# Sync-queue order of weight loads, residual store and adjacency loads at the boundary between the two layers of a raw-Bass graph-attention kernel

A Trainium2 kernel in raw Bass, reviewed for correctness before it was run.

## The reference

~~~python
import numpy as np
import jax
import jax.numpy as jnp
def _softmax(x, axis=-1):
    return jax.nn.softmax(x, axis=axis)
def _gelu(x):
    return jax.nn.gelu(x, approximate=True)
def _silu(x):
    return jax.nn.silu(x)
def _sigmoid(x):
    return jax.nn.sigmoid(x)
def _layernorm(x, axis=-1, eps=1e-05):
    m = jnp.mean(x, axis=axis, keepdims=True)
    v = jnp.var(x, axis=axis, keepdims=True)
    return (x - m) / jnp.sqrt(v + eps)
def _scatter_add(tgt, idx, src, axis=0):
    return tgt.at[idx].add(src)
def _segment_sum(src, seg, n):
    return jax.ops.segment_sum(src, seg, n)
kernel_name = 'mk_adj_resnorm_d2_adj_r2_e02530'
def setup_inputs(seed: int=0):
    np.random.seed(seed)
    _w = jnp.asarray
    def _rec_inputs():
        import jax
        import jax.numpy as jnp
        _gk = jax.random.key(seed)
        x = -0.0001538 + 1 * jax.random.normal(jax.random.fold_in(_gk, 1), (16, 512, 384), jnp.float32)
        _w = (1.0 + jnp.arange(512, dtype=jnp.float32)) ** (-0.5)
        _w = _w / _w.mean()
        _pij = jnp.clip(0.0078125 * _w[:, None] * _w[None, :], 0.0, 1.0)
        _a = jax.random.uniform(jax.random.fold_in(_gk, 2), (16, 512, 512)) < _pij
        _a = jnp.logical_or(_a, jnp.swapaxes(_a, -1, -2))
        _a = jnp.logical_or(_a, jnp.eye(512, dtype=bool))
        _af = _a.astype(jnp.float32)
        _af = _af * jax.random.uniform(jax.random.fold_in(_gk, 3), (16, 512, 512), jnp.float32, 0.05, 4.42607)
        adj = _af
        return (x, adj)
    x, adj = _rec_inputs()
    def _L0_gnn_setup():
        import jax, jax.numpy as jnp
        import numpy as np
        NUM_HEADS = 12
        HIDDEN = 384
        HEAD = HIDDEN // NUM_HEADS
        B, N = (16, 256)
        key = jax.random.key(seed)
        ks = jax.random.split(key, 9)
        s = 0.02
        return {'x': jax.random.normal(ks[0], (B, N, HIDDEN), jnp.float32), 'spatial_encoding': jax.random.normal(ks[1], (B, N, N), jnp.float32), 'edge_encoding': jax.random.normal(ks[2], (B, N, N), jnp.float32), 'Wq': jax.random.normal(ks[3], (HIDDEN, HIDDEN), jnp.float32) * s, 'Wk': jax.random.normal(ks[4], (HIDDEN, HIDDEN), jnp.float32) * s, 'Wv': jax.random.normal(ks[5], (HIDDEN, HIDDEN), jnp.float32) * s, 'bv': jax.random.normal(ks[6], (HIDDEN,), jnp.float32) * s, 'Wo': jax.random.normal(ks[7], (HIDDEN, HIDDEN), jnp.float32) * s, 'bo': jax.random.normal(ks[8], (HIDDEN,), jnp.float32) * s}
    _L0_gnn_all = _L0_gnn_setup()
    _L0_gnn_in = {k: v for k, v in _L0_gnn_all.items() if k in ('Wq', 'Wk', 'Wv', 'bv', 'Wo', 'bo')}
    del _L0_gnn_all
    def _L1_gnn_setup():
        import jax, jax.numpy as jnp
        import numpy as np
        B, N, D, H = (8, 512, 384, 12)
        HD = D // H
        def _split_heads(x):
            b, n, _ = x.shape
            return x.reshape(b, n, H, HD).transpose(0, 2, 1, 3)
        key = jax.random.key(seed)
        ks = jax.random.split(key, 10)
        input_graph = jax.random.normal(ks[0], (B, N, D), dtype=jnp.float32)
        u = jax.random.uniform(ks[1], (B, N, N), dtype=jnp.float32)
        keep = jax.random.uniform(ks[2], (B, N, N)) < 0.15
        adj = jnp.where(keep, u, 0.0)
        s = 1.0 / np.sqrt(D)
        Wq = jax.random.normal(ks[3], (D, D), dtype=jnp.float32) * s
        bq = jnp.zeros((D,), dtype=jnp.float32)
        Wk = jax.random.normal(ks[4], (D, D), dtype=jnp.float32) * s
        bk = jnp.zeros((D,), dtype=jnp.float32)
        Wv = jax.random.normal(ks[5], (D, D), dtype=jnp.float32) * s
        bv = jnp.zeros((D,), dtype=jnp.float32)
        beta = jnp.asarray(0.1, dtype=jnp.float32)
        return {'input_graph': input_graph, 'adj': adj, 'Wq': Wq, 'bq': bq, 'Wk': Wk, 'bk': bk, 'Wv': Wv, 'bv': bv, 'beta': beta}
    _L1_gnn_all = _L1_gnn_setup()
    _L1_gnn_in = {k: v for k, v in _L1_gnn_all.items() if k in ('Wq', 'bq', 'Wk', 'bk', 'Wv', 'bv', 'beta')}
    del _L1_gnn_all
    return {'x': x, 'adj': adj, 'L0_gnn_Wq': _L0_gnn_in['Wq'], 'L0_gnn_Wk': _L0_gnn_in['Wk'], 'L0_gnn_Wv': _L0_gnn_in['Wv'], 'L0_gnn_bv': _L0_gnn_in['bv'], 'L0_gnn_Wo': _L0_gnn_in['Wo'], 'L0_gnn_bo': _L0_gnn_in['bo'], 'L1_gnn_Wq': _L1_gnn_in['Wq'], 'L1_gnn_bq': _L1_gnn_in['bq'], 'L1_gnn_Wk': _L1_gnn_in['Wk'], 'L1_gnn_bk': _L1_gnn_in['bk'], 'L1_gnn_Wv': _L1_gnn_in['Wv'], 'L1_gnn_bv': _L1_gnn_in['bv'], 'L1_gnn_beta': _L1_gnn_in['beta']}
def reference(x, adj, L0_gnn_Wq, L0_gnn_Wk, L0_gnn_Wv, L0_gnn_bv, L0_gnn_Wo, L0_gnn_bo, L1_gnn_Wq, L1_gnn_bq, L1_gnn_Wk, L1_gnn_bk, L1_gnn_Wv, L1_gnn_bv, L1_gnn_beta):
    import jax
    import jax.numpy as jnp
    def _L0_gnn_ref(x, spatial_encoding, edge_encoding, Wq, Wk, Wv, bv, Wo, bo):
        import jax, jax.numpy as jnp
        import numpy as np
        NUM_HEADS = 12
        HIDDEN = 384
        HEAD = HIDDEN // NUM_HEADS
        B, N = (16, 256)
        b, n, h = x.shape
        scale = jnp.asarray(HIDDEN, x.dtype) ** (-0.5)
        q = (x @ Wq.T).reshape(b, n, NUM_HEADS, HEAD)
        k = (x @ Wk.T).reshape(b, n, NUM_HEADS, HEAD)
        v = (x @ Wv.T + bv).reshape(b, n, NUM_HEADS, HEAD)
        bias = (spatial_encoding + edge_encoding)[:, None]
        scores = jnp.einsum('bqhd,bkhd->bhqk', q, k) * scale + bias
        row_nonzero = jnp.any(scores != 0, axis=-1, keepdims=True)
        scores = jnp.where(row_nonzero, scores, -jnp.inf)
        p = jax.nn.softmax(scores, axis=-1)
        p = jnp.nan_to_num(p)
        out = jnp.einsum('bhqk,bkhd->bqhd', p, v).reshape(b, n, h)
        return out @ Wo.T + bo
    def _L1_gnn_ref(input_graph, adj, Wq, bq, Wk, bk, Wv, bv, beta):
        import jax, jax.numpy as jnp
        import numpy as np
        B, N, D, H = (8, 512, 384, 12)
        HD = D // H
        def _split_heads(x):
            b, n, _ = x.shape
            return x.reshape(b, n, H, HD).transpose(0, 2, 1, 3)
        q = _split_heads(input_graph @ Wq + bq)
        k = _split_heads(input_graph @ Wk + bk)
        v = _split_heads(input_graph @ Wv + bv)
        scores = jnp.einsum('bhqd,bhkd->bhqk', q, k) / jnp.sqrt(jnp.asarray(HD, input_graph.dtype))
        adj_e = adj[:, None, :, :]
        scores = scores + beta * adj_e
        scores = jnp.where(adj_e > 0, scores, jnp.asarray(-9000000000000000.0, scores.dtype))
        probs = jax.nn.softmax(scores, axis=-1)
        out = jnp.einsum('bhqk,bhkd->bhqd', probs, v)
        return out.transpose(0, 2, 1, 3).reshape(input_graph.shape[0], input_graph.shape[1], D)
    x = _layernorm(x + _L0_gnn_ref(x, adj, adj, L0_gnn_Wq, L0_gnn_Wk, L0_gnn_Wv, L0_gnn_bv, L0_gnn_Wo, L0_gnn_bo), axis=-1)
    x = _layernorm(x + _L1_gnn_ref(x, adj, L1_gnn_Wq, L1_gnn_bq, L1_gnn_Wk, L1_gnn_bk, L1_gnn_Wv, L1_gnn_bv, L1_gnn_beta), axis=-1)
    return x
_drawn_inputs = setup_inputs
def setup_inputs(seed=0):
    import zlib
    import numpy as np
    out = dict(_drawn_inputs(seed))
    spreads = {'L1_gnn_bq': (0.0, 0.1), 'L1_gnn_bk': (0.0, 0.8), 'L1_gnn_bv': (0.0, 0.1)}
    factors = {'L0_gnn_Wq': 8.0, 'L0_gnn_Wk': 8.0, 'L0_gnn_bv': 4.922}
    for name, (base, spread) in spreads.items():
        noise = np.random.default_rng([zlib.crc32(name.encode()), seed]).standard_normal(out[name].shape)
        drawn = base * np.exp(spread * noise) if base else spread * noise
        out[name] = jnp.asarray(drawn.astype(out[name].dtype))
    for name, factor in factors.items():
        out[name] = (out[name] * factor).astype(out[name].dtype)
    return out
~~~

## The kernel before

This version deadlocked:

~~~text
DeadlockException: Deadlock detected!
simulate(): machine quiescent with 12 timeline(s) still parked — deadlock:
  core 0 I-273: parked on SemWait { wait: SyncWait { sync_type: semaphore, id: 156, ant_name: Some("normed"), wait_mode: sem_ge_imm, wait_value: Some(15), wait_reg: None }, receive_overhead_ns: 0 }
  core 0 I-2827: parked on DeviceAcquire { device: Engine { engine: PE, component: WAIT_STAGE }, role: OTHER, parts: DeviceParts { mask: 65535, mode: 0 } }
  core 0 I-2827: parked on SemWait { wait: SyncWait { sync_type: semaphore, id: 123, ant_name: Some("maxed"), wait_mode: sem_ge_imm, wait_value: Some(752), wait_reg: None }, receive_overhead_ns: 29 }
  core 0 I-2829: parked on DeviceAcquire { device: Engine { engine: PE, component: WAIT_STAGE }, role: OTHER, parts: DeviceParts { mask: 65535, mode: 0 } }
  core 0 I-565: parked on SemWait { wait: SyncWait { sync_type: semaphore, id: 154, ant_name: Some("var_out"), wait_mode: sem_ge_imm, wait_value: Some(15), wait_reg: None }, receive_overhead_ns: 35 }
  core 0 I-567: parked on DeviceAcquire { device: Engine { engine: Pool, component: WAIT_STAGE }, role: OTHER, parts: DeviceParts { mask: 65535, mode: 0 } }
  core 0 I-6304: parked on SemWait { wait: SyncWait { sync_type: semaphore, id: 103, ant_name: Some("w_loaded"), wait_mode: sem_ge_imm, wait_value: Some(96), wait_reg: None }, receive_overhead_ns: 8 }
[cut]
~~~

~~~python
from contextlib import ExitStack
import concourse.bass as bass
from concourse import mybir
F32 = mybir.dt.float32
F32R = mybir.dt.float32r
ALU = mybir.AluOpType
ACT = mybir.ActivationFunctionType
P = 128
B, N, D, H = 16, 512, 384, 12
HD = D // H
GH = P // HD
G = H // GH
C = N // P
HALF = N // 2
BLOCKS = 2 * G
PAIRS = GH * BLOCKS
AHEAD = 3
STACK = 3 * HD
RING = 3
MASKED = -9000000000000000.0
LN_EPS = 1e-5
BIG = 3.0e38
DMA = 16
SLOTS = AHEAD + 1
TBANKS = 3
SLOTS_OF_UNIT = 2 * PAIRS
PARTS = {"x": 1, "q": 2, "k": 2, "v": 2, "n": 1, "b": 1, "w": 2}
SCHEDULES = (
    [("n", "post", 0, 6), ("n", "post", 1, 7), ("n", "post", 2, 8), ("n", "post", 3, 9),
     ("b", "post", 0, 10), ("b", "post", 1, 11), ("q", "own", 2, 12), ("b", "post", 2, 14),
     ("k", "own", 2, 15), ("b", "post", 3, 17), ("w", "post", 0, 18), ("w", "post", 1, 20),
     ("w", "post", 2, 22), ("w", "post", 3, 24), ("x", "next", 0, 26), ("x", "next", 1, 27),
     ("x", "next", 2, 28), ("q", "next", 0, 30), ("k", "next", 0, 32), ("v", "next", 0, 34),
     ("v", "next", 1, 36), ("v", "next", 2, 38), ("v", "next", 3, 40), ("q", "next", 1, 43),
     ("k", "next", 1, 45)],
    [("n", "post", 0, 6), ("n", "post", 1, 8), ("n", "post", 2, 10), ("n", "post", 3, 11),
     ("q", "own", 2, 13), ("k", "own", 2, 15), ("x", "next", 0, 20), ("x", "next", 1, 22),
     ("x", "next", 2, 24), ("q", "next", 0, 29), ("k", "next", 0, 31), ("v", "next", 0, 34),
     ("v", "next", 1, 36), ("v", "next", 2, 38), ("v", "next", 3, 40), ("q", "next", 1, 43),
     ("k", "next", 1, 45)],
)
FIRST_JOBS = [("x", 0), ("x", 1), ("x", 2), ("q", 0), ("k", 0), ("v", 0), ("v", 1), ("v", 2), ("v", 3),
              ("q", 1), ("k", 1)]
WEIGHT_SLOTS = (18, 24, 30)
BIAS_SLOTS = (34, 44)
NORM_SLOT = (27, 13)
def bank(order, n):
    return (len(order) - n) % 2
ON_ACT = [t % 8 not in (1, 4, 6) for t in range(2 * PAIRS)]
class Unit:
    def __init__(self, layer, graph):
        self.layer, self.graph = layer, graph
    def before(self):
        if self.layer and isinstance(self.graph, int) and self.graph == 0:
            return Unit(0, B - 1)
        return Unit(self.layer, self.graph - 1)
class Signal:
    def __init__(self, sem, layer0, layer1=None):
        self.sem = sem
        self.per = (layer0, layer0 if layer1 is None else layer1)
    def at(self, unit, count):
        return unit.graph * self.per[unit.layer] + (unit.layer * B * self.per[0] + count)
    def begun(self, unit, count):
        value = self.at(unit, count)
        return not isinstance(value, int) or value > 0
def place(p):
    block = p // GH
    return block, block // 2, block % 2, p % GH
def two_layer_graph_attention(nc, x, adj, wq0, wk0, wv0, bv0, wo0, bo0,
                              wq1, bq1, wk1, bk1, wv1, bv1, beta, out):
    with ExitStack() as ctx:
        def sb(name, shape, dt=F32):
            return ctx.enter_context(nc.sbuf_tensor(name, [P] + shape, dt))
        def signal(name, layer0=1, layer1=None):
            return Signal(ctx.enter_context(nc.semaphore(name)), layer0, layer1)
        x1 = nc.dram_tensor("x1_scratch", [B, N, D], F32, kind="Internal").ap()
        ident = sb("ident", [P])
        raw = sb("raw", [G * D])
        w_raw = raw[:].rearrange("p (t n) -> p t n", t=G)
        adj_raw = raw[:, 0:2 * N].rearrange("p (c n) -> p c n", c=2)
        w_hi = sb("w_hi", [3, G, D], F32R)
        w_lo = sb("w_lo", [3, G, D], F32R)
        wo_hi = sb("wo_hi", [G, D], F32R)
        wo_lo = sb("wo_lo", [G, D], F32R)
        bq_col = sb("bq_col", [G])
        bk_col = sb("bk_col", [G])
        bv_row = sb("bv_row", [2, D])
        bo_row = sb("bo_row", [D])
        beta_col = sb("beta_col", [1])
        pow_col = sb("pow_col", [C])
        bias = sb("bias", [C, N])
        x_in = sb("x_in", [C, D])
        v_new = x_in
        att = x_in
        x_res = sb("x_res", [C, D])
        xT_hi = sb("xT_hi", [G, N], F32R)
        xT_lo = sb("xT_lo", [G, N], F32R)
        attT_hi = sb("attT_hi", [G, N], F32R)
        attT_lo = sb("attT_lo", [G, N], F32R)
        qk = sb("qk", [4, N], F32R)
        q_lo, q_hi, k_hi, k_lo = (qk[:, i, :] for i in range(4))
        stack = sb("stack", [H, 2, N], F32R)
        v_sb = sb("v_sb", [G, C, P])
        minus_s = sb("minus_s", [SLOTS, 2, N])
        probs = minus_s
        row_tmp = sb("row_tmp", [D])
        probsT = sb("probsT", [2, GH, C, HALF])
        minus_max = sb("minus_max", [RING, 2, GH])
        sums = sb("sums", [RING, 2, GH])
        zero_row = sb("zero_row", [2, GH])
        rinv = sb("rinv", [C, H])
        oT = sb("oT", [G, N])
        stats = sb("stats", [C, 6])
        mean_var = sb("mean_var", [C, 2])
        var_eps = sb("var_eps", [C])
        rstd = sb("rstd", [C])
        ps_s = ctx.enter_context(nc.psum_tensor("ps_s", [P, 2, N], F32))
        ps_t = ctx.enter_context(nc.psum_tensor("ps_t", [P, TBANKS, C, P], F32))
        ps_o = ctx.enter_context(nc.psum_tensor("ps_o", [P, N], F32))
        ps_jobs = ctx.enter_context(nc.psum_tensor("ps_jobs", [P, 2, N], F32))
        setup_loaded = signal("setup_loaded")
        setup_pool = signal("setup_pool")
        setup_scaled = signal("setup_scaled")
        w_loaded = signal("w_loaded")
        w_hi_out, w_lo_out = signal("w_hi_out"), signal("w_lo_out")
        raw_loaded = signal("raw_loaded", 2 * DMA)
        xin_loaded = signal("xin_loaded", DMA)
        xres_loaded = signal("xres_loaded", DMA)
        stored = signal("stored", DMA)
        stacked = [signal(f"stacked{h}", 3 * DMA) for h in range(H)]
        scored = signal("scored", 2 * PAIRS)
        maxed = signal("maxed", 2 * PAIRS)
        expd = signal("expd", 2 * PAIRS)
        turned = signal("turned", 2 * PAIRS)
        turned_out_act = signal("turned_out_act", sum(ON_ACT))
        turned_out_dve = signal("turned_out_dve", 2 * PAIRS - sum(ON_ACT))
        o_ready, o_out = signal("o_ready", BLOCKS), signal("o_out", BLOCKS)
        per_job = {"x": (G, G), "q": (G, G), "k": (G, G), "v": (C, C), "n": (C, C), "b": (C, 0), "w": (C, 0)}
        job_ready = {j: signal(f"{j}_ready", *n) for j, n in per_job.items()}
        job_hi = {j: signal(f"{j}_hi_out", *per_job[j]) for j in "xqkb"}
        summed = signal("summed", C)
        job_out = {j: signal(f"{j}_out", *per_job[j]) for j in "xqkvnb"} | {"w": summed}
        inverted = signal("inverted", BLOCKS)
        inverting = signal("inverting", 4 * BLOCKS, BLOCKS)
        bias_masked = signal("bias_masked", 0, 2)
        bias_out = signal("bias_out", 2)
        stats_out = signal("stats_out", C)
        mean_out = signal("mean_out", C)
        var_out = signal("var_out", 1)
        rstd_out = signal("rstd_out", 1)
        normed = signal("normed", 1)
        v_placed = signal("v_placed", G)
        bo_added = signal("bo_added", 1, 0)
        waits_carried = signal("waits_carried")
        def nodes(t, unit):
            return t[unit.graph].rearrange("(c p) d -> p c d", p=P)
        def turned_out(t):
            act = sum(ON_ACT[:t % (2 * PAIRS) + 1]) + t // (2 * PAIRS) * sum(ON_ACT)
            return (turned_out_act, act) if ON_ACT[t] else (turned_out_dve, t + 1 - act)
        def jobs_in(slot, own, post, nxt):
            jobs = SCHEDULES[0 if post is None else post.layer]
            found = []
            for n, (kind, whose, i, start) in enumerate(jobs):
                unit = {"own": own, "post": post, "next": nxt}[whose]
                if unit is not None and start <= slot < start + PARTS[kind]:
                    found.append((kind, unit, i, slot - start, bank(jobs, n)))
            return found
        def jobs_done(slot, own, post, nxt):
            return [(kind, unit, i, b) for kind, unit, i, part, b in jobs_in(slot, own, post, nxt)
                    if part == PARTS[kind] - 1]
        def first_jobs():
            return [(kind, Unit(0, 0), i, bank(FIRST_JOBS, n)) for n, (kind, i) in enumerate(FIRST_JOBS)]
        def last_jobs():
            return [("n", LAST, i, i % 2) for i in range(C)]
        def coming(slot, own, nxt):
            unit, t = (own, slot + 2 * AHEAD) if slot + 2 * AHEAD < SLOTS_OF_UNIT \
                else (nxt, slot + 2 * AHEAD - SLOTS_OF_UNIT)
            return None if unit is None else (unit, t // 2, t % 2)
        def units(eng, body):
            body(Unit(0, 0), None, Unit(0, 1))
            with eng.Fori(1, B - 1) as graph:
                body(Unit(0, graph), Unit(0, graph - 1), Unit(0, graph + 1))
            body(Unit(0, B - 1), Unit(0, B - 2), Unit(1, 0))
            body(Unit(1, 0), Unit(0, B - 1), Unit(1, 1))
            with eng.Fori(1, B - 1) as graph:
                body(Unit(1, graph), Unit(1, graph - 1), Unit(1, graph + 1))
            body(Unit(1, B - 1), Unit(1, B - 2), None)
        LAST = Unit(1, B - 1)
        weights = [(wq0, 0), (wk0, 1), (wv0, 2), (wo0, None), (wq1, 0), (wk1, 1), (wv1, 2)]
        scale = {0: float(D) ** -0.5, 4: float(HD) ** -0.5}
        block = ctx.enter_context(nc.Block())
        @block.sync
        def _(sp):
            def load_weight(i):
                if i:
                    sp.wait_ge(w_lo_out.sem, i)
                sp.dma_start(w_raw, weights[i][0].rearrange("(t p) n -> p t n", p=P)).then_inc(w_loaded.sem, DMA)
            def load_adj(unit, half):
                if bias_out.begun(unit, half):
                    sp.wait_ge(bias_out.sem, bias_out.at(unit, half))
                sp.dma_start(adj_raw, nodes(adj, unit)[:, 2 * half:2 * half + 2, :]).then_inc(raw_loaded.sem, DMA)
            def load_xin(unit, own, post):
                source = x1 if unit.layer else x
                if own is not None:
                    sp.wait_ge(v_placed.sem, v_placed.at(own, G))
                if post is not None and post.layer == 0:
                    sp.wait_ge(job_ready["b"].sem, job_ready["b"].at(post, C))
                sp.dma_start(x_in[:], nodes(source, unit)).then_inc(xin_loaded.sem, DMA)
            def load_xres(unit):
                sp.dma_start(x_res[:], nodes(x1 if unit.layer else x, unit)).then_inc(xres_loaded.sem, DMA)
            def store(post):
                sp.wait_ge(normed.sem, normed.at(post, 1))
                target = out if post.layer else x1
                sp.dma_start(nodes(target, post), x_res[:]).then_inc(stored.sem, DMA)
                sp.wait_ge(stored.sem, stored.at(post, DMA))
            def stack_group(unit, g):
                sp.wait_ge(job_out["q"].sem, job_out["q"].at(unit, g + 1))
                sp.wait_ge(job_out["k"].sem, job_out["k"].at(unit, g + 1))
                for h in range(GH):
                    for row, (first, step) in enumerate(((1, 1), (0, 2), (1, 2))):
                        sp.dma_start(stack[HD * row:HD * row + HD, GH * g + h].bitcast(F32),
                                     qk[HD * h:HD * h + HD, first:first + step + 1:step, :].bitcast(F32))\
                            .then_inc(stacked[GH * g + h].sem, DMA)
            def unit(own, post, nxt):
                stack_group(own, 1)
                if nxt is not None:
                    if nxt.layer == own.layer:
                        load_adj(nxt, 0)
                    else:
                        load_weight(4)
                    load_xin(nxt, own, post)
                stack_group(own, 2)
                if post is not None:
                    store(post)
                    load_xres(own)
                if nxt is not None:
                    if nxt.layer != own.layer:
                        load_weight(5)
                        load_weight(6)
                        sp.wait_ge(w_lo_out.sem, 7)
                        load_adj(nxt, 0)
                    stack_group(nxt, 0)
                    load_adj(nxt, 1)
            first = Unit(0, 0)
            load_xin(first, None, None)
            load_weight(0)
            sp.dma_start(bv_row[:, 0, :], bv0.partition_broadcast(P)).then_inc(setup_loaded.sem, DMA)
            sp.dma_start(bv_row[:, 1, :], bv1.partition_broadcast(P)).then_inc(setup_loaded.sem, DMA)
            sp.dma_start(bo_row[:], bo0.partition_broadcast(P)).then_inc(setup_loaded.sem, DMA)
            sp.dma_start(beta_col[:], beta.partition_broadcast(P)).then_inc(setup_loaded.sem, DMA)
            sp.dma_start(bq_col[:], bq1.rearrange("(g p) -> p g", p=P),
                         allow_slow_non_contiguous=True).then_inc(setup_loaded.sem, DMA)
            sp.dma_start(bk_col[:], bk1.rearrange("(g p) -> p g", p=P),
                         allow_slow_non_contiguous=True).then_inc(setup_loaded.sem, DMA)
            for i in range(1, 4):
                load_weight(i)
            sp.wait_ge(w_lo_out.sem, 4)
            load_adj(first, 0)
            load_xres(first)
            stack_group(first, 0)
            load_adj(first, 1)
            units(sp, unit)
            store(LAST)
        @block.gpsimd
        def _(pool):
            pool.memset(ident[:], 0.0).then_inc(setup_pool.sem, 1)
            pool.memset(pow_col[:], -0.5).then_inc(setup_pool.sem, 1)
            pool.wait_ge(setup_pool.sem, 2)
            pool.affine_select(out=ident[:], in_=ident[:], compare_op=ALU.not_equal, fill=1.0, base=0,
                               pattern=[[-1, P]], channel_multiplier=1).then_inc(setup_pool.sem, 1)
            def post_stage(post):
                if post.layer == 0:
                    pool.wait_ge(xres_loaded.sem, xres_loaded.at(post, DMA))
                    pool.tensor_tensor(x_res[:], x_res[:], bo_row[:, None, :].to_broadcast([P, C, D]),
                                       ALU.add).then_inc(bo_added.sem, 1)
                pool.wait_ge(var_out.sem, var_out.at(post, 1))
                pool.tensor_tensor(rstd[:], var_eps[:], pow_col[:], ALU.pow).then_inc(rstd_out.sem, 1)
            def place_values(unit, g):
                pool.wait_ge(job_out["v"].sem, job_out["v"].at(unit, C))
                before = unit.before()
                if o_ready.begun(before, 2 * g + 2):
                    pool.wait_ge(o_ready.sem, o_ready.at(before, 2 * g + 2))
                cols = slice(P * g, P * g + P)
                pool.tensor_tensor(v_sb[:, g], v_new[:, :, cols],
                                   bv_row[:, unit.layer, None, cols].to_broadcast([P, C, P]),
                                   ALU.add).then_inc(v_placed.sem, 1)
            def unit(own, post, nxt):
                place_values(own, 2)
                if post is not None:
                    post_stage(post)
                if nxt is not None:
                    place_values(nxt, 0)
                    place_values(nxt, 1)
            pool.wait_ge(setup_loaded.sem, 6 * DMA)
            place_values(Unit(0, 0), 0)
            place_values(Unit(0, 0), 1)
            units(pool, unit)
            post_stage(LAST)
        @block.tensor
        def _(pe):
            def products(ps, a, b, part, of):
                terms = [(s, m, t) for s, m in ((a[0], b[0]), (a[0], b[1]), (a[1], b[0])) for t in range(G)]
                size = -(-len(terms) // of)
                for k, (s, m, t) in enumerate(terms):
                    if k // size == part:
                        mm = pe.matmul(ps, s(t), m(t), start=(k == 0), stop=(k == len(terms) - 1))
                return mm
            def cols(tile, *at):
                lead, (a, b) = at[:-1], at[-1]
                return lambda t: tile[(slice(None), *lead, t, slice(a, b))]
            def job(kind, unit, i, part, ps_job):
                of = PARTS[kind]
                w = w_hi, w_lo
                xT = xT_hi, xT_lo
                if kind == "x":
                    if i == 0:
                        pe.wait_ge(xin_loaded.sem, xin_loaded.at(unit, DMA))
                    for c in range(C):
                        mm = pe.transpose(ps_job[:, P * c:P * c + P], x_in[:, c, P * i:P * i + P], ident[:])
                elif kind in "qk":
                    m = "qk".index(kind)
                    pe.wait_ge(job_out["x"].sem, job_out["x"].at(unit, G))
                    pe.wait_ge(w_lo_out.sem, 7 if unit.layer else 3)
                    mm = products(ps_job, [cols(t, m, (P * i, P * i + P)) for t in w],
                                  [cols(t, (0, N)) for t in xT], part, of)
                elif kind == "v":
                    mm = products(ps_job[:, 0:D], [cols(t, (P * i, P * i + P)) for t in xT],
                                  [cols(t, 2, (0, D)) for t in w], part, of)
                elif kind == "n":
                    if i == 0:
                        pe.wait_ge(o_out.sem, o_out.at(unit, BLOCKS))
                    for g in range(G):
                        mm = pe.transpose(ps_job[:, P * g:P * g + P], oT[:, g, P * i:P * i + P], ident[:])
                elif kind == "b":
                    pe.wait_ge(job_out["n"].sem, job_out["n"].at(unit, i + 1))
                    for g in range(G):
                        mm = pe.transpose(ps_job[:, P * g:P * g + P], att[:, i, P * g:P * g + P], ident[:])
                elif kind == "w":
                    if i == 0:
                        pe.wait_ge(w_lo_out.sem, 4)
                    pe.wait_ge(job_out["b"].sem, job_out["b"].at(unit, i + 1))
                    mm = products(ps_job[:, 0:D], [cols(t, (P * i, P * i + P)) for t in (attT_hi, attT_lo)],
                                  [cols(t, (0, D)) for t in (wo_hi, wo_lo)], part, of)
                if part == of - 1:
                    mm.then_inc(job_ready[kind].sem, 1)
            holder = {}
            def side_job(kind, unit, i, part, bank):
                if part == 0:
                    if bank in holder:
                        before, its_unit, n = holder[bank]
                        pe.wait_ge(job_out[before].sem, job_out[before].at(its_unit, n + 1))
                    holder[bank] = kind, unit, i
                job(kind, unit, i, part, ps_jobs[:, bank])
            def score(unit, p, c):
                _, g, half, h = place(p)
                head = GH * g + h
                if half == 0 and c == 0:
                    pe.wait_ge(stacked[head].sem, stacked[head].at(unit, 3 * DMA))
                if maxed.begun(unit, 2 * p + c - 1):
                    pe.wait_ge(maxed.sem, maxed.at(unit, 2 * p + c - 1))
                q0 = P * (2 * half + c)
                pe.matmul(ps_s[:, c, :], stack[0:STACK, head, 0, q0:q0 + P],
                          stack[0:STACK, head, 1, :], start=True, stop=True).then_inc(scored.sem, 1)
            def turn(unit, p, c):
                t = 2 * p + c
                out_of_bank, count = turned_out(t - TBANKS)
                if out_of_bank.begun(unit, count):
                    pe.wait_ge(out_of_bank.sem, out_of_bank.at(unit, count))
                pe.wait_ge(expd.sem, expd.at(unit, t + 1))
                for kc in range(C):
                    mm = pe.transpose(ps_t[:, t % TBANKS, kc, :], probs[:, p % SLOTS, c, P * kc:P * kc + P], ident[:])
                mm.then_inc(turned.sem, 1)
            def weigh_values(unit, b, kc):
                g, half = b // 2, b % 2
                if half == 0 and kc == 0:
                    pe.wait_ge(v_placed.sem, v_placed.at(unit, g + 1))
                if kc == 0:
                    end = 2 * GH * (b + 1)
                    for t in {ON_ACT[t]: t for t in range(end - 8, end)}.values():
                        in_sbuf, count = turned_out(t)
                        pe.wait_ge(in_sbuf.sem, in_sbuf.at(unit, count))
                    if o_out.begun(unit, b):
                        pe.wait_ge(o_out.sem, o_out.at(unit, b))
                for h in range(GH):
                    mm = pe.matmul(ps_o[HD * h:HD * h + HD, HALF * half:HALF * half + HALF],
                                   v_sb[:, g, kc, HD * h:HD * h + HD], probsT[:, b % 2, h, kc, :],
                                   start=(kc == 0), stop=(kc == C - 1))
                if kc == C - 1:
                    mm.then_inc(o_ready.sem, 1)
            def unit(own, post, nxt):
                holder.update({0: ("q", own, 1), 1: ("k", own, 1)})
                for slot in range(SLOTS_OF_UNIT):
                    scoring = coming(slot, own, nxt)
                    if scoring is not None:
                        score(*scoring)
                    turn(own, slot // 2, slot % 2)
                    kc = slot % (2 * GH) - 1
                    if 0 <= kc < C:
                        if slot > 2 * GH:
                            weigh_values(own, slot // (2 * GH) - 1, kc)
                        elif post is not None:
                            weigh_values(post, BLOCKS - 1, kc)
                    for todo in jobs_in(slot, own, post, nxt):
                        side_job(*todo)
            pe.wait_ge(setup_pool.sem, 3)
            for kind, its_unit, i, b in first_jobs():
                for part in range(PARTS[kind]):
                    side_job(kind, its_unit, i, part, b)
            for t in range(2 * AHEAD):
                score(Unit(0, 0), t // 2, t % 2)
            units(pe, unit)
            for kc in range(C):
                weigh_values(LAST, BLOCKS - 1, kc)
            holder.clear()
            for kind, its_unit, i, b in last_jobs():
                side_job(kind, its_unit, i, 0, b)
        @block.scalar
        def _(act):
            def split_weight(i):
                m = weights[i][1]
                act.wait_ge(w_loaded.sem, DMA * (i + 1))
                if i == 4:
                    act.wait_ge(job_ready["k"].sem, job_ready["k"].at(Unit(0, B - 1), G))
                hi = wo_hi[:] if m is None else w_hi[:, m]
                act.activation(hi, w_raw, ACT.Copy, scale=scale.get(i, 1.0)).then_inc(w_hi_out.sem, 1)
            def job(kind, unit, i, bank):
                if kind not in "xqkbv":
                    return
                ps_job = ps_jobs[:, bank]
                act.wait_ge(job_ready[kind].sem, job_ready[kind].at(unit, i + 1))
                if kind == "v":
                    if v_placed.begun(unit, 0):
                        act.wait_ge(v_placed.sem, v_placed.at(unit, 0))
                    act.activation(v_new[:, i, :], ps_job[:, 0:D], ACT.Copy).then_inc(job_out["v"].sem, 1)
                    return
                if kind == "b":
                    act.activation(attT_hi[:, :, P * i:P * i + P], ps_job[:, 0:D].rearrange("p (g q) -> p g q", g=G),
                                   ACT.Copy).then_inc(job_hi["b"].sem, 1)
                    return
                if kind in "qk":
                    before, g = (unit, i - 1) if i else (unit.before(), G - 1)
                    for head in range(GH * g, GH * g + GH):
                        if stacked[head].begun(before, 3 * DMA):
                            act.wait_ge(stacked[head].sem, stacked[head].at(before, 3 * DMA))
                to = {"x": xT_hi[:, i, :], "q": q_hi, "k": k_hi}[kind]
                if kind in "qk" and unit.layer:
                    col = (bq_col if kind == "q" else bk_col)[:, i:i + 1]
                    done = act.activation(to, ps_job, ACT.Identity, bias=col)
                else:
                    done = act.activation(to, ps_job, ACT.Copy)
                done.then_inc(job_hi[kind].sem, 1)
            def exponentials(unit, p, c):
                b, _, _, h = place(p)
                if p % GH == 0 and c == 0:
                    if inverted.begun(unit, b - RING + 1):
                        act.wait_ge(inverted.sem, inverted.at(unit, b - RING + 1))
                act.wait_ge(maxed.sem, maxed.at(unit, 2 * p + c + 1))
                act.activation(probs[:, p % SLOTS, c, :], minus_s[:, p % SLOTS, c, :], ACT.Exp,
                               bias=minus_max[:, b % RING, c, h:h + 1], scale=-1.0,
                               accum_out=sums[:, b % RING, c, h:h + 1]).then_inc(expd.sem, 1)
            def turned_copy(unit, t):
                b, _, _, h = place(t // 2)
                c = t % 2
                if o_ready.begun(unit, b - 1):
                    act.wait_ge(o_ready.sem, o_ready.at(unit, b - 1))
                act.wait_ge(turned.sem, turned.at(unit, t + 1))
                act.activation(probsT[:, b % 2, h, :, P * c:P * c + P], ps_t[:, t % TBANKS],
                               ACT.Copy).then_inc(turned_out_act.sem, 1)
            def o_copy(unit, b):
                g, half = b // 2, b % 2
                act.wait_ge(o_ready.sem, o_ready.at(unit, b + 1))
                if g == 0:
                    if job_ready["n"].begun(unit.before(), 2 * half + 2):
                        act.wait_ge(job_ready["n"].sem, job_ready["n"].at(unit.before(), 2 * half + 2))
                cols = slice(HALF * half, HALF * half + HALF)
                act.activation(oT[:, g, cols], ps_o[:, cols], ACT.Copy).then_inc(o_out.sem, 1)
            def unit(own, post, nxt):
                for slot in range(SLOTS_OF_UNIT):
                    scoring = coming(slot, own, nxt)
                    if scoring is not None:
                        exponentials(*scoring)
                    if slot:
                        for todo in jobs_done(slot - 1, own, post, nxt):
                            job(*todo)
                    if slot % (2 * GH) == C + 1:
                        if slot > 2 * GH:
                            o_copy(own, slot // (2 * GH) - 1)
                        elif post is not None:
                            o_copy(post, BLOCKS - 1)
                    if ON_ACT[slot]:
                        turned_copy(own, slot)
                    if nxt is not None and nxt.layer != own.layer and slot in WEIGHT_SLOTS:
                        split_weight(4 + WEIGHT_SLOTS.index(slot))
            for i in range(4):
                split_weight(i)
            act.wait_ge(setup_scaled.sem, 1)
            for todo in first_jobs():
                job(*todo)
            for t in range(2 * AHEAD):
                exponentials(Unit(0, 0), t // 2, t % 2)
            units(act, unit)
            o_copy(LAST, BLOCKS - 1)
        @block.vector
        def _(dve):
            def carry_wait():
                dve.sem_inc(waits_carried.sem, 1)
            def split_weight(i):
                m = weights[i][1]
                dve.wait_ge(w_hi_out.sem, i + 1)
                hi, lo = (wo_hi[:], wo_lo[:]) if m is None else (w_hi[:, m], w_lo[:, m])
                flat = "p t n -> p (t n)"
                dve.scalar_tensor_tensor(lo.rearrange(flat), w_raw.rearrange(flat), scale.get(i, 1.0),
                                         hi.bitcast(F32).rearrange(flat), ALU.mult,
                                         ALU.subtract).then_inc(w_lo_out.sem, 1)
            def make_bias(unit, half):
                to = bias[:, 2 * half:2 * half + 2, :]
                dve.wait_ge(raw_loaded.sem, raw_loaded.at(unit, DMA * (half + 1)))
                if unit.layer == 0:
                    dve.tensor_scalar(to, adj_raw, 2.0, None, ALU.mult).then_inc(bias_out.sem, 1)
                else:
                    dve.tensor_scalar(to, adj_raw, 0.0, MASKED, ALU.is_le, ALU.mult).then_inc(bias_masked.sem, 1)
                    dve.wait_ge(bias_masked.sem, bias_masked.at(unit, half + 1))
                    dve.scalar_tensor_tensor(to, adj_raw, beta_col[:, 0:1], to, ALU.mult,
                                             ALU.add).then_inc(bias_out.sem, 1)
            def maxima(unit, p, c):
                b, g, half, h = place(p)
                if p % GH == 0 and g == 0 and c == 0:
                    dve.wait_ge(bias_out.sem, bias_out.at(unit, half + 1))
                dve.wait_ge(scored.sem, scored.at(unit, 2 * p + c + 1))
                carry_wait()
                dve.tensor_tensor_reduce(minus_s[:, p % SLOTS, c, :], ps_s[:, c, :], bias[:, 2 * half + c, :],
                                         -1.0, BIG, ALU.add, ALU.min,
                                         minus_max[:, b % RING, c, h:h + 1]).then_inc(maxed.sem, 1)
            def invert(unit, b):
                g, half = b // 2, b % 2
                to = rinv[:, 2 * half:2 * half + 2, GH * g:GH * g + GH]
                dve.wait_ge(expd.sem, expd.at(unit, 2 * GH * (b + 1)))
                s, m = sums[:, b % RING], minus_max[:, b % RING]
                if unit.layer:
                    dve.reciprocal(to, s).then_inc(inverted.sem, 1)
                    return
                dve.reciprocal(to, s).then_inc(inverting.sem, 1)
                dve.tensor_scalar(zero_row[:], s, float(N), None, ALU.is_equal).then_inc(inverting.sem, 1)
                dve.wait_ge(inverting.sem, inverting.at(unit, 4 * b + 2))
                dve.scalar_tensor_tensor(zero_row[:], m, 0.0, zero_row[:], ALU.is_equal,
                                         ALU.mult).then_inc(inverting.sem, 1)
                dve.wait_ge(inverting.sem, inverting.at(unit, 4 * b + 3))
                dve.tensor_scalar(zero_row[:], zero_row[:], -1.0, 1.0, ALU.mult, ALU.add).then_inc(inverting.sem, 1)
                dve.wait_ge(inverting.sem, inverting.at(unit, 4 * b + 4))
                dve.tensor_tensor(to, to, zero_row[:], ALU.mult).then_inc(inverted.sem, 1)
            def turned_copy(unit, t):
                b, _, _, h = place(t // 2)
                c = t % 2
                if o_ready.begun(unit, b - 1):
                    dve.wait_ge(o_ready.sem, o_ready.at(unit, b - 1))
                dve.wait_ge(turned.sem, turned.at(unit, t + 1))
                dve.tensor_copy(probsT[:, b % 2, h, :, P * c:P * c + P],
                                ps_t[:, t % TBANKS]).then_inc(turned_out_dve.sem, 1)
            def row_stats(unit, c):
                dve.wait_ge(summed.sem, summed.at(unit, c + 1))
                dve.bn_stats(stats[:, c, :], x_res[:, c, :]).then_inc(stats_out.sem, 1)
            def job(kind, unit, i, bank):
                if kind == "v":
                    return
                ps_job = ps_jobs[:, bank]
                if kind in job_hi:
                    dve.wait_ge(job_hi[kind].sem, job_hi[kind].at(unit, i + 1))
                    if kind == "x":
                        hi, lo = xT_hi[:, i, :], xT_lo[:, i, :]
                    elif kind == "b":
                        hi, lo = attT_hi[:, :, P * i:P * i + P], attT_lo[:, :, P * i:P * i + P]
                    else:
                        hi, lo = (q_hi, q_lo) if kind == "q" else (k_hi, k_lo)
                    if kind == "b":
                        done = dve.tensor_tensor(lo, ps_job[:, 0:D].rearrange("p (g q) -> p g q", g=G),
                                                 hi.bitcast(F32), ALU.subtract)
                    elif kind in "qk" and unit.layer:
                        col = (bq_col if kind == "q" else bk_col)[:, i:i + 1]
                        done = dve.scalar_tensor_tensor(lo, ps_job, col, hi.bitcast(F32), ALU.add, ALU.subtract)
                    else:
                        done = dve.tensor_tensor(lo, ps_job, hi.bitcast(F32), ALU.subtract)
                    done.then_inc(job_out[kind].sem, 1)
                    return
                dve.wait_ge(job_ready[kind].sem, job_ready[kind].at(unit, i + 1))
                if kind == "n":
                    if i == 0 and unit.layer == 0:
                        dve.wait_ge(v_placed.sem, v_placed.at(unit, 2 * G))
                    if i == 0:
                        dve.wait_ge(inverted.sem, inverted.at(unit, BLOCKS))
                    to = row_tmp[:] if unit.layer else att[:, i, :]
                    if unit.layer and summed.begun(unit, i):
                        dve.wait_ge(summed.sem, summed.at(unit, i))
                    dve.tensor_tensor(to.rearrange("p (h d) -> p h d", h=H),
                                      ps_job[:, 0:D].rearrange("p (h d) -> p h d", h=H),
                                      rinv[:, i, :, None].to_broadcast([P, H, HD]),
                                      ALU.mult).then_inc(job_out["n"].sem, 1)
                    if unit.layer:
                        if i == 0:
                            dve.wait_ge(xres_loaded.sem, xres_loaded.at(unit, DMA))
                        dve.wait_ge(job_out["n"].sem, job_out["n"].at(unit, i + 1))
                        dve.tensor_tensor(x_res[:, i, :], to, x_res[:, i, :],
                                          ALU.add).then_inc(summed.sem, 1)
                        row_stats(unit, i)
                elif kind == "w":
                    if i == 0:
                        dve.wait_ge(bo_added.sem, bo_added.at(unit, 1))
                    dve.tensor_tensor(x_res[:, i, :], ps_job[:, 0:D], x_res[:, i, :], ALU.add)\
                        .then_inc(summed.sem, 1)
                    row_stats(unit, i)
            def layer_norm_mean(unit):
                for c in range(C):
                    if c == 0:
                        dve.wait_ge(stats_out.sem, stats_out.at(unit, C))
                        carry_wait()
                    dve.bn_aggr(mean_var[:, c, :], stats[:, c, :]).then_inc(mean_out.sem, 1)
                dve.wait_ge(mean_out.sem, mean_out.at(unit, C))
                dve.tensor_scalar(var_eps[:], mean_var[:, :, 1], LN_EPS, None, ALU.add).then_inc(var_out.sem, 1)
            def layer_norm(unit):
                dve.wait_ge(rstd_out.sem, rstd_out.at(unit, 1))
                for c in range(C):
                    done = dve.tensor_scalar(x_res[:, c, :], x_res[:, c, :], mean_var[:, c, 0:1], rstd[:, c:c + 1],
                                             ALU.subtract, ALU.mult)
                done.then_inc(normed.sem, 1)
            def unit(own, post, nxt):
                for slot in range(SLOTS_OF_UNIT):
                    scoring = coming(slot, own, nxt)
                    if scoring is not None:
                        maxima(*scoring)
                    if not ON_ACT[slot]:
                        turned_copy(own, slot)
                    if slot:
                        for todo in jobs_done(slot - 1, own, post, nxt):
                            job(*todo)
                    if slot % (2 * GH) == C:
                        if slot > 2 * GH:
                            invert(own, slot // (2 * GH) - 1)
                        elif post is not None:
                            invert(post, BLOCKS - 1)
                    if post is not None:
                        if slot == NORM_SLOT[post.layer]:
                            layer_norm_mean(post)
                        if slot == NORM_SLOT[post.layer] + 2:
                            layer_norm(post)
                    if nxt is not None:
                        if slot in BIAS_SLOTS:
                            make_bias(nxt, BIAS_SLOTS.index(slot))
                        if nxt.layer != own.layer and slot in WEIGHT_SLOTS:
                            split_weight(4 + WEIGHT_SLOTS.index(slot))
            dve.wait_ge(setup_loaded.sem, 6 * DMA)
            dve.tensor_scalar(bq_col[:], bq_col[:], scale[4], None, ALU.mult).then_inc(setup_scaled.sem, 1)
            for i in range(4):
                split_weight(i)
            for todo in first_jobs():
                job(*todo)
            make_bias(Unit(0, 0), 0)
            make_bias(Unit(0, 0), 1)
            for t in range(2 * AHEAD):
                maxima(Unit(0, 0), t // 2, t % 2)
            units(dve, unit)
            invert(LAST, BLOCKS - 1)
            for todo in last_jobs():
                job(*todo)
            layer_norm_mean(LAST)
            layer_norm(LAST)
_INS = ["x", "adj", "L0_gnn_Wq", "L0_gnn_Wk", "L0_gnn_Wv", "L0_gnn_bv", "L0_gnn_Wo", "L0_gnn_bo",
        "L1_gnn_Wq", "L1_gnn_bq", "L1_gnn_Wk", "L1_gnn_bk", "L1_gnn_Wv", "L1_gnn_bv", "L1_gnn_beta"]
_TRANSPOSED = ("L0_gnn_Wq", "L0_gnn_Wk", "L0_gnn_Wv", "L0_gnn_Wo")
def kernel(**inputs):
    import numpy as _np
    import concourse.bacc as _bacc
    from concourse import mybir as _mybir
    from concourse.bass_utils import run_bass_kernel_spmd as _run
    nc = _bacc.Bacc("TRN2", target_bir_lowering=False, num_devices=1)
    arrays, args = {}, []
    for name in _INS:
        a = _np.asarray(inputs[name])
        if name in _TRANSPOSED:
            a = a.T
        a = _np.ascontiguousarray(a.reshape(1) if a.ndim == 0 else a)
        arrays[f"in_{name}_dram"] = a
        args.append(nc.dram_tensor(f"in_{name}_dram", a.shape, _mybir.dt.from_np(a.dtype), kind="ExternalInput").ap())
    o = nc.dram_tensor("out_0_dram", (B, N, D), F32, kind="ExternalOutput").ap()
    two_layer_graph_attention(nc, *args, o)
    r = _run(nc, [arrays], core_ids=[0])
    return r.results[0]["out_0_dram"]
~~~

## The change

The kernel runs two graph-attention layers with residual layer norms over 16 graphs, software-pipelined across five engines with hand-counted semaphores. During the last layer-0 unit the three layer-1 projection weights pass one at a time through the shared `raw` staging buffer and are split into high and low parts at slots 18, 24 and 30. The change issues the second and third weight loads before the sync queue waits to store the previous graph's normalised rows. The vector engine can then split the second weight before it reaches the layer norm that the store waits for.

~~~diff
--- before.py
+++ after.py
@@ -229,15 +229,16 @@
                     else:
                         load_weight(4)
                     load_xin(nxt, own, post)
                 stack_group(own, 2)
+                if nxt is not None and nxt.layer != own.layer:
+                    load_weight(5)
+                    load_weight(6)
                 if post is not None:
                     store(post)
                     load_xres(own)
                 if nxt is not None:
                     if nxt.layer != own.layer:
-                        load_weight(5)
-                        load_weight(6)
                         sp.wait_ge(w_lo_out.sem, 7)
                         load_adj(nxt, 0)
                     stack_group(nxt, 0)
                     load_adj(nxt, 1)
~~~

## The check

The check is the build for the chip, then a run in the instruction-level simulator with its race detector on. The run must end, and the outputs must be finite and agree with the reference within bounds. The ways it can end:

A. it passes
B. a data race: two accesses to the same memory (SBUF, PSUM or DRAM) that nothing orders, a PSUM bank conflict among them
C. a semaphore race: a wait that different increments can meet, or an increment or clear that is not ordered with a wait and can change what the wait sees
D. deadlock or hang: instructions wait on each other for ever, whether the build finds the cycle, the simulator stops, or the run times out
E. NaN or inf turns up in an output or on the way
F. wrong values: finite, but they differ from the reference by more than the check allows
G. a read of memory that was never written or still holds another tile's data, or an access out of bounds
H. the build refuses the kernel: no space, an operand or instruction that the hardware rules do not allow, or a check of the builder such as low-precision accumulation
I. the chip stops the program with an error

## The review, before the run

**The old cycle.** In the body with own=(0,15), post=(0,14), nxt=(1,0), SP sat in `store(post)` waiting for `normed` ≥ 15. DVE raises that at slot 29 (`NORM_SLOT[0]` + 2). DVE was stuck at slot 24 in `split_weight(5)`, because ACT waited for `w_loaded` ≥ 96 and that load stood behind the store. This matches the parked waits.

**SP order now, with the slot that satisfies each wait.**
- `stack_group(own, 1)` needs q/k count 2, reached in the previous body.
- `load_weight(4)` needs `w_lo_out` ≥ 4, true since setup.
- `load_xin` needs `v_placed` 48 (after PE slots 1–4) and `job_ready["b"]` (PE slot 17).
- `stack_group(own, 2)` needs the third k job: PE slots 15–16, DVE slot 17.
- `load_weight(5)` needs `w_lo_out` ≥ 5: DVE slot 18, which itself needs only load 4.
- `load_weight(6)` needs `w_lo_out` ≥ 6: DVE slot 24, which needs load 5, already issued.
- `store(post)` needs slot 29, which needs neither load 6 nor anything later on SP.
- `w_lo_out` ≥ 7 comes at DVE slot 30; `load_adj(nxt, 0)` is consumed at slot 34; `stack_group(nxt, 0)` is needed by the score at slot 42; `load_adj(nxt, 1)` at slot 44.

Every wait points to an earlier slot.

**PE at slot 30.** The first layer-1 q job waits for `w_lo_out` ≥ 7. PE issues `score` and `turn` before side jobs. So DVE's `maxima` and `turned_copy` (30 % 8 = 6, DVE's copy) and ACT's exponential at slot 30 can finish before their `split_weight(6)`. No cycle.

**`raw` reuse.** Load 5 follows DVE's split 4, which followed ACT's read through `w_hi_out`; load 6 likewise. Only one load is in flight, so `w_loaded` thresholds 80, 96 and 112 are unambiguous. Load 4 has no `bias_out` wait. It is ordered behind `make_bias` at slot 44 by the q/k `job_out` that DVE raises at slot 45 and later. `load_adj(nxt, 0)` stays behind the wait for 7.

**Weights overwritten.** ACT's `if i == 4` wait for the third k job of (0,15) covers w_hi 0 and 1. The v jobs are earlier in PE order. DVE's low parts follow through `w_hi_out`.

**Code the old run never reached.**
- Layer-1 offsets: `bias_out` for (1,0) starts at 32, `raw_loaded` at 512, `v_placed` at 48; `bias_masked` has per-layer counts (0, 2). All match the increments.
- `v_placed.at((0,15), 2 * G)` = 51 = `at((1,0), G)`.
- `Unit.before` maps (1,0) to (0,15).
- Schedule 1 ends with q in bank 0 and k in bank 1, as `holder.update` assumes. Its n, q, k, x and v jobs wait for their bank's previous reader.
- `row_tmp` is guarded by `summed`, `x_res` by `xres_loaded`, and `rinv` is rewritten from slot 12 after that slot's n job.
- `oT` waits for `job_ready["n"]` before group 0 is rewritten.
- Bias half 0 is last read at slot 33 and rewritten at 34; half 1 is last read at 41 and rewritten at 44.
- `x1[15]` is stored in body (1,0) and read in body (1,14); SP waits for `stored`.
- In the tail, `holder.clear()` drops bank waits, but PE has already waited on the group-2 `stacked` semaphores, which follow `job_out` of q and k.

**PSUM.** `ps_o` halves share a bank. `weigh_values` waits for `o_out`, so no group is open or being read when the next starts; the Trainium skill's "PSUM — Partial Sum Buffer" requires this.

**Numerics.** Masked entries become about -9e15, and the self-loop keeps each row's maximum an unmasked score. `bq_col` and `wq1` both carry HD^-0.5, and high/low products keep precision. No fresh uninitialised read appears.

**Least trust.** Layer 1 as a whole: its bias, mask and `row_tmp` path has not executed before. After that comes `load_weight(4)`, whose order depends on DVE finishing its work in order.

A 83%, B 5%, C 2%, D 4%, E 1%, F 3%, G 1%, H 0.5%, I 0.5%.

Forecast: A.

## The result

The version passed the check.

## Why

**The cycle that was broken.** In code order, the old sync queue held `store(post)` ahead of `load_weight(5)`. On the vector queue, `split_weight(5)` at slot 24 stands ahead of `layer_norm_mean` (slot 27) and `layer_norm` (slot 29). The sync engine therefore waited for `normed`, which the vector engine raises at slot 29. The vector engine waited at slot 24, through ACT's `w_hi_out`, for a load that the sync engine had not issued.

The earlier run's parked waits count out to this:
- `normed` 15 is 14 + 1, the store of graph 14.
- `w_loaded` 96 is 16 × 6, the wait of ACT's `split_weight(5)`.
- `var_out` 15 is Pool waiting for slot 27's result.
- `maxed` 752 is 15 × 48 + 32, which PE's score of t = 33 needs at slot 27. A vector engine stopped at slot 24 has finished the maximum of t = 30, so `maxed` stands at 751.

**Why the new order cannot close it.** `load_weight(5)` needs `w_lo_out` ≥ 5 (slot 18). `load_weight(6)` needs `w_lo_out` ≥ 6 (slot 24), which rests on load 5 and on nothing behind it on the sync queue. `store(post)` needs slot 29, which rests on neither load 6 nor anything later on the sync queue. Only load 5 had to move: load 6 behind the store would be issued after slot 29, and its split stands at slot 30 (by the code, not run).

**The staging buffer.** With the loads adjacent, `sp.wait_ge(w_lo_out.sem, i)` alone keeps load 6 off `raw` while weight 5 is being read. It covers both readers, because the vector split first waits for ACT's `w_hi_out`. Without it, load 6 could overwrite bytes still to be read. Two loads would also share `w_loaded` in flight, so 96 would no longer mean that load 5 had landed.

**The staging buffer on entry and exit.** Load 4 has no `bias_out` wait. It stands after `stack_group(own, 1)`, whose q and k counts the vector engine raises at slots 45 and 47, after `make_bias` at slot 44. On exit, `sp.wait_ge(w_lo_out.sem, 7)` holds `load_adj(nxt, 0)` back until the last split has finished reading.

**Slot 30, which has no slack.** PE's first layer-1 q job starts there and waits for `w_lo_out` ≥ 7, which the split at slot 30 supplies. It works because PE issues `score` and `turn` of slot 30 before its side jobs. The vector engine's `maxima` and `turned_copy` of slot 30 can then finish and let it reach the split. Had the last of `WEIGHT_SLOTS` been 31, the vector engine would first need PE's score of slot 31, behind the blocked q job. That would be a new deadlock (not run).

**Weights still in use.** `if i == 4` makes ACT wait for the third k job of graph 15, which PE finishes at slot 16. The layer-0 v jobs precede it on PE. The low parts follow through `w_hi_out`.

**What the evidence settles.** The two runs differ only in where these loads stand, so the old order caused the stop. The old run stopped before any layer-1 body, so the pass is the first evidence shown for those bodies. It checks them together and does not show which wait was needed or how close any value came to its bound.

## On a chip

No run on a chip is shown. The DMA page of the Trainium skill says a shared semaphore can reach its count early when two DMAs in flight use it; by the code, `w_loaded` has only one load in flight, so that hazard looks closed for these loads. Real timings, and how the chip's `Exp` and F32R products compare with the simulator's, are left open by what is shown.

## The review in hindsight

The forecast was right. The deciding step was giving each wait in the new sync-queue order, up to the store, the point that supplies it: "needs neither load 6 nor anything later on SP". It also tested slot 30 for a second cycle and found why PE's order inside the slot saves it.

Two points could have gone further. "This matches the parked waits" was stated without arithmetic; `maxed` 752 against the 751 reached at slot 24 would have fixed the stalled slot exactly. The review also did not separate the two moved loads: only load 5 belonged to the cycle. Slot 30 was rightly closed as safe. None of this changes the forecast.

## What to carry to other kernels

When a queue feeds a shared staging buffer and also waits for results, write beside each of its waits the point in the other engine's program that supplies it. No wait may stand ahead of work that its own supplier needs first. When transfers are moved next to each other, check that a wait still holds each one until the readers of the buffer's earlier contents have finished, and that no two in flight share a semaphore on which a single transfer is waited for. Parked wait values in a deadlock report, less any fixed offset and divided by the count per trip, give the trip and step that the parked engine is waiting for.
